# A change to a kernel

A Trainium2 kernel in Tile for eight cores. Each change is traced through the code before it is run; then its result is given, and at the end why.

## The inputs

From the reference program:

~~~python
kernel_name = 'mk_seq_preln_d2_jaxref_r8_88d67a'
~~~

The reference program's inputs, by name, type and shape, before any split over the cores:

~~~text
L0_attn_x: bfloat16 [16, 256, 128]
L0_attn_Wqkv: bfloat16 [1536, 128]
L0_attn_Wo: bfloat16 [128, 512]
L0_ffn_W1: bfloat16 [8, 128, 512]
L0_ffn_b1: bfloat16 [8, 512]
L0_ffn_W2: bfloat16 [8, 512, 128]
L0_ffn_b2: bfloat16 [8, 128]
L0_ffn_Wr: bfloat16 [128, 8]
L0_ffn_br: bfloat16 [8]
L1_attn_w_attn: bfloat16 [128, 384]
L1_attn_w_proj: bfloat16 [128, 128]
L1_ffn_Wg: bfloat16 [128, 8]
L1_ffn_W1: bfloat16 [8, 128, 256]
L1_ffn_W2: bfloat16 [8, 256, 128]
~~~

## The kernel

This version passes the check below.

~~~python
from contextlib import nullcontext
import numpy as np
import ml_dtypes
import concourse.bass as bass
import concourse.tile as tile
from concourse import mybir
from concourse.replica_groups import get_cc_xor_peer_info
F32 = mybir.dt.float32
F16 = mybir.dt.float16
BF16 = mybir.dt.bfloat16
ALU = mybir.AluOpType
ACT = mybir.ActivationFunctionType
AX = mybir.AxisListType
NEG = -1.0e30
GROUPS = [list(range(8))]
def input_shard_spec():
    return {"L0_attn_x": (("core_a", "core_b", "hbm"), None, None)}
def _pe():
    pos = np.arange(256, dtype=np.float32)[:, None]
    div = np.exp(np.arange(0, 64, 2, dtype=np.float32) * np.float32(-np.log(10000.0) / 64))
    ang = (pos * div).astype(np.float32)
    return np.ascontiguousarray(np.stack([np.sin(ang), np.cos(ang)], axis=-1).reshape(256, 64).T)
def kernel(tc, ins, outs):
    nc = tc.nc
    V, S, G, T = nc.vector, nc.scalar, nc.gpsimd, nc.tensor
    bf = ml_dtypes.bfloat16
    def const(name, arr):
        return nc.inline_tensor(np.ascontiguousarray(arr), name=name)
    ar = np.arange(128)
    i128 = np.eye(128, dtype=np.float32)
    tri = np.where(ar[:, None] >= ar[None, :], 0.0, NEG)
    c_0 = const("c_0", np.zeros((1, 4096), bf))
    c_i = const("c_i", i128.astype(np.float16))
    c_ib = const("c_ib", i128.astype(bf))
    c_b = const("c_b", np.concatenate([tri, np.concatenate([tri.T[:64, :64]] * 2, 0)], 1).astype(bf))
    pe = _pe()
    pe_hi = pe.astype(np.float16)
    pe_lo = (pe - pe_hi.astype(np.float32)).astype(np.float16)
    i2 = np.concatenate([np.eye(64)] * 2, 1)
    seln = (ar[:, None] % 16 == np.arange(16)[None, :])
    wgeo = np.array([2.0 ** -16] + [2.0 ** -(17 - t) - 2.0 ** -(18 - t) for t in range(2, 17)]) / 8
    c_h = const("c_h", np.concatenate([np.concatenate([i2, i2], 0), np.concatenate([pe_hi, pe_lo], 0), np.ones((128, 128)), seln], 1).astype(np.float16))
    c8 = np.zeros((128, 8, 128), np.float32)
    c8[ar, :, ar] = 8.0 - np.arange(8)[None, :]
    c_8 = const("c_8", c8.reshape(128, 1024).astype(np.float16))
    c_f = const("c_f", np.concatenate([i128, np.concatenate([pe, pe], 0)], 1).astype(np.float32))
    hm4 = ((ar[:, None] // 8) % 4 == np.arange(4)[None, :])
    bm = (ar[:, None] // 8 == (np.arange(144) // 9)[None, :])
    causT = (ar[:, None] % 64 <= np.arange(64)[None, :])
    t16 = (ar % 16)[:, None] + 1.0
    thr0 = 2.0 ** -(17 - t16)
    nsel = seln * (8.0 * wgeo[None, :])
    c_l = const("c_l", np.concatenate([hm4, bm, causT, seln, t16, thr0,
                                       np.broadcast_to(8.0 * wgeo[None, :], (128, 16)),
                                       np.broadcast_to(np.tile(8.0 - np.arange(8), 4)[None, :], (128, 32))], 1).astype(np.float32))
    NL = 4 + 144 + 64 + 16 + 1 + 1 + 16 + 32
    with tc.sbuf_pool(name="cst", bufs=1) as cst, tc.sbuf_pool(name="sb", bufs=1) as sb, \
            tc.sbuf_pool(name="wk", bufs=3) as wk, tc.psum_pool(name="ps", bufs=4) as pp:
        def ps(shape, dt=F32, b=0):
            return pp.tile(shape, dt, name="psb" if b else "psa", tag="psb" if b else "psa")
        x_bf = sb.tile([128, 4, 128], BF16, name="x_bf")
        nc.sync.dma_start(out=x_bf[:].rearrange("p (b u) d -> p b (u d)", b=2),
                          in_=ins["L0_attn_x"][:, :, :].flatten().rearrange("(b p ud) -> p b ud", b=2, p=128))
        idht = cst.tile([128, 128], F16, name="idht")
        nc.scalar.dma_start(out=idht[:], in_=c_i[:, :])
        idbt = cst.tile([128, 128], BF16, name="idbt")
        nc.sync.dma_start(out=idbt[:], in_=c_ib[:, :])
        idh, idb = idht[:], idbt[:]
        wq_raw = sb.tile([128, 3, 4, 128], BF16, name="wq_raw")
        wqv = ins["L0_attn_Wqkv"][:, :].rearrange("(t p n) e -> p t (n e)", t=3, n=4)
        nc.sync.dma_start(out=wq_raw[:, 0:2].rearrange("p t n e -> p t (n e)"), in_=wqv[:, 0:2])
        nc.scalar.dma_start(out=wq_raw[:, 2:3].rearrange("p t n e -> p t (n e)"), in_=wqv[:, 2:3])
        cht = cst.tile([128, 128 + 256 + 128 + 16], F16, name="cht")
        nc.sync.dma_start(out=cht[:], in_=c_h[:, :])
        i2t, pehl, ones_h = cht[:, 0:128], cht[:, 128:384], cht[:, 384:512]
        sel_h = cht[:, 512:528]
        cbt = cst.tile([128, 192], BF16, name="cbt")
        nc.sync.dma_start(out=cbt[:], in_=c_b[:, :])
        t_tri, t_triT = cbt[:, 0:128], cbt[:, 128:192]
        cft = cst.tile([128, 384], F32, name="cft")
        nc.sync.dma_start(out=cft[:], in_=c_f[:, :])
        idf, pef = cft[:, 0:128], cft[:, 128:384]
        wo_raw = sb.tile([128, 512], BF16, name="wo_raw")
        nc.sync.dma_start(out=wo_raw[:], in_=ins["L0_attn_Wo"][:, :])
        wr_bf = sb.tile([128, 8], BF16, name="wr_bf")
        nc.sync.dma_start(out=wr_bf[:], in_=ins["L0_ffn_Wr"][:, :])
        br_bf = sb.tile([128, 8], BF16, name="br_bf")
        nc.sync.dma_start(out=br_bf[:], in_=ins["L0_ffn_br"][:].rearrange("(a b) -> a b", a=1).to_broadcast([128, 8]))
        clt = cst.tile([128, NL], F32, name="clt")
        nc.sync.dma_start(out=clt[:], in_=c_l[:, :])
        c8t = cst.tile([128, 8, 128], F16, name="c8t")
        nc.sync.dma_start(out=c8t[:].rearrange("p e f -> p (e f)"), in_=c_8[:, :])
        b2 = sb.tile([8, 128], BF16, name="b2")
        nc.sync.dma_start(out=b2[:], in_=ins["L0_ffn_b2"][:, :])
        W1r = sb.tile([128, 8, 512], BF16, name="W1r", tag="W1r")
        W10 = sb.tile([128, 8, 512], BF16, name="W10", tag="W10")
        nc.sync.dma_start(out=W10[0:1].rearrange("p e f -> p (e f)"), in_=c_0[:, :])
        nc.sync.dma_start(out=W1r[0:1].rearrange("p e f -> p (e f)"), in_=ins["L0_ffn_b1"][:, :].flatten().rearrange("(a b) -> a b", a=1))
        W1 = sb.tile([128, 8, 512], F16, name="W1")
        W2 = sb.tile([128, 8, 4, 128], BF16, name="W2")
        for q in range(4):
            es = slice(2 * q, 2 * q + 2)
            nc.sync.dma_start(out=W1r[1:128, es], in_=ins["L0_ffn_W1"][es, 1:128].rearrange("e d f -> d e f"))
            nc.sync.dma_start(out=W10[1:128, es], in_=ins["L0_ffn_W1"][es, 0:1, :].rearrange("e d f -> d e f").to_broadcast([127, 2, 512]))
            nc.sync.dma_start(out=W2[:, es].rearrange("p e c d -> p e (c d)"),
                              in_=ins["L0_ffn_W2"][es].rearrange("e (f c) d -> f e (c d)", c=4))
        wa = sb.tile([128, 384], BF16, name="wa")
        nc.sync.dma_start(out=wa[:], in_=ins["L1_attn_w_attn"][:, :])
        wp = sb.tile([128, 128], BF16, name="wp")
        nc.sync.dma_start(out=wp[:], in_=ins["L1_attn_w_proj"][:, :])
        wg_bf = sb.tile([128, 8], BF16, name="wg_bf")
        nc.sync.dma_start(out=wg_bf[:], in_=ins["L1_ffn_Wg"][:, :])
        t_hm, t_bm, t_causT = clt[:, 0:4], clt[:, 4:148], clt[:, 148:212]
        t_sel, t_t16, t_thr0, t_wgeo = clt[:, 212:228], clt[:, 228:229], clt[:, 229:230], clt[:, 230:246]
        t_rev = clt[:, 246:278].rearrange("p (t e) -> p t e", t=4)
        V1 = sb.tile([128, 8, 256], BF16, name="V1w")
        V2 = sb.tile([128, 8, 2, 128], BF16, name="V2w")
        for q in range(2):
            es = slice(4 * q, 4 * q + 4)
            nc.sync.dma_start(out=V1[:, es], in_=ins["L1_ffn_W1"][es].rearrange("e d f -> d e f"))
            nc.sync.dma_start(out=V2[:, es].rearrange("p e c d -> p e (c d)"),
                              in_=ins["L1_ffn_W2"][es].rearrange("e (f c) d -> f e (c d)", c=2))
        nhalf = cst.tile([128, 2], F32, name="nhalf")
        G.memset(nhalf[:], -0.5)
        S.preload_act_table(ACT.Exp)
        warm = cst.tile([128, 512], BF16, name="warm")
        V.memset(warm[:], 0.0)
        pw = ps([128, 512])
        for i in range(8):
            T.matmul(pw[:, :], warm[:, 0:128], warm[:], start=True, stop=True)
        def stats(x, b):
            st = wk.tile([128, 2, 6], F32, name="st")
            mv = wk.tile([128, 2, 2], F32, name="mv")
            rs = wk.tile([128, 2], F32, name="rs")
            for u in range(2):
                V.bn_stats(st[:, u, :], x[:, 2 * b + u, :])
                V.bn_aggr(mv[:, u, :], st[:, u, :])
            add = V.tensor_scalar_add(rs[:], mv[:, :, 1], 1e-5)
            G.tensor_tensor(rs[:], rs[:], nhalf[:], ALU.pow)
            return mv, rs, add
        def layernorm(x, out, b, c0=0, mr=None):
            mv, rs = mr or stats(x, b)[:2]
            for u in range(2):
                V.tensor_scalar(out[:, 2 * b + u, c0:], x[:, 2 * b + u, c0:], mv[:, u, 0:1], rs[:, u:u + 1], ALU.subtract, ALU.mult)
        def natural(dst, b):
            return dst[:, b * 256:(b + 1) * 256].rearrange("d (p u) -> d u p", u=2)
        xn = sb.tile([128, 4, 128], F16, name="xn")
        xnT = sb.tile([128, 512], F16, name="xnT")
        def norm_x(b):
            layernorm(x_bf, xn, b)
            p = ps([128, 2, 128], F16, b)
            for u in range(2):
                T.transpose(p[:, u, :], xn[:, 2 * b + u, :], idh)
            return V.tensor_copy(natural(xnT, b), p[:, :, :])
        norm_x(0)
        WT = sb.tile([128, 3, 8, 64], BF16, name="WT")
        for n in range(4):
            p = ps([128, 3, 128], BF16, n % 2)
            for t in range(3):
                T.transpose(p[:, t, :], wq_raw[:, t, n, :], idb)
            (V.tensor_copy if n == 2 else S.copy)(
                WT[:, :, :, :].rearrange("p c h (a n) -> p n h c a", n=4)[:, n],
                p[:, :, :].rearrange("p t q -> p (t q)").rearrange("p (h c a) -> p h c a", h=8, c=3))
        QT = sb.tile([128, 4, 512], F16, name="QT")
        KT = sb.tile([128, 4, 512], F16, name="KT")
        Va = sb.tile([128, 4, 8, 65], F16, name="Va")
        G.memset(Va[:, :, :, 64:65], 1.0)
        WoT = sb.tile([128, 4, 128], BF16, name="WoT")
        def qk(b):
            cb = slice(b * 256, b * 256 + 256)
            for j2 in range(2):
                for w in range(2):
                    p = ps([128, 2, 256], F32, b)
                    for j in range(2):
                        jj = 2 * j2 + j
                        T.matmul(p[:, j, :], WT[:, w, 2 * jj:2 * jj + 2, :].rearrange("p a b -> p (a b)"), xnT[:, cb], start=(w == 0 or j == 0), stop=(w == 0))
                    if w == 0:
                        V.tensor_tensor(QT[:, 2 * j2:2 * j2 + 2, cb], p[:, :, :], pef.unsqueeze(1).to_broadcast([128, 2, 256]), ALU.add)
                    else:
                        T.matmul(p[:, :, :], i2t, pehl.unsqueeze(1).to_broadcast([128, 2, 256]), start=False, stop=True)
                        S.activation(KT[:, 2 * j2:2 * j2 + 2, cb], p[:, :, :], ACT.Copy, scale=0.125)
        def vproj(b):
            for t in range(2 * b, 2 * b + 2):
                p = ps([128, 8, 64], F32, b)
                T.matmul(p[:, :, :], xnT[:, t * 128:(t + 1) * 128], WT[:, 2, :, :], start=True, stop=True)
                (S.copy if t % 2 else V.tensor_copy)(Va[:, t, :, 0:64], p[:, :, :])
        def wot():
            p = ps([128, 4, 128], BF16)
            for j in range(4):
                T.transpose(p[:, j, :], wo_raw[:, j * 128:(j + 1) * 128], idb)
            S.copy(WoT[:], p[:, :, :])
        for e in range(8):
            G.tensor_tensor(W1[:, e, :], W1r[:, e, :], W10[:, e, :], ALU.subtract)
        def centred(name, w):
            p = ps([128, 8])
            T.matmul(p[:, :], ones_h, w[:], start=True, stop=True)
            f = sb.tile([128, 8], F32, name=name)
            V.scalar_tensor_tensor(f[:], p[:, :], -1.0 / 128, w[:], ALU.mult, ALU.add)
            return f
        x1 = sb.tile([128, 4, 128], F32, name="x1")
        oT = sb.tile([128, 4, 512], F16, name="oT")
        def attn(b, mark=None):
            behind = lambda: tc.issue_after(mark.ins) if mark else nullcontext()
            ob = b * 256
            negm = wk.tile([128, 2, 2, 4], F32, name="negm", bufs=2)
            P0 = wk.tile([128, 8, 128], F16, name="P0", bufs=2)
            P1 = wk.tile([128, 8, 256], F16, name="P1", bufs=2)
            def tile0():
                pa = [ps([128, 4, 128], F32, b), ps([128, 4, 128], F32, b)]
                for par in range(2):
                    T.matmul(pa[par][:, :, :], idb, t_tri.unsqueeze(1).to_broadcast([128, 4, 128]), start=True, stop=False)
                for j in range(4):
                    for par in range(2):
                        r = slice(par * 64, par * 64 + 64)
                        T.matmul(pa[par][:, j, :], QT[r, j, ob:ob + 128], KT[r, j, ob:ob + 128], start=False, stop=(j == 3))
                for par in range(2):
                    V.tensor_reduce(negm[:, 0, par, :], pa[par][:, :, :], AX.X, ALU.max, negate=True)
                    for j in range(4):
                        S.activation(P0[:, 2 * j + par, :], pa[par][:, j, :], ACT.Exp, bias=negm[:, 0, par, j:j + 1])
            def tile1(jj):
                pb = [ps([128, 2, 256], F32, b), ps([128, 2, 256], F32, b)]
                for j2 in range(2):
                    for par in range(2):
                        r = slice(par * 64, par * 64 + 64)
                        T.matmul(pb[par][:, j2, :], QT[r, jj * 2 + j2, ob + 128:ob + 256], KT[r, jj * 2 + j2, ob:ob + 256], start=(j2 == 0), stop=False)
                for par in range(2):
                    T.matmul(pb[par][:, :, 128:256], idb, t_tri.unsqueeze(1).to_broadcast([128, 2, 128]), start=False, stop=True)
                    cut = V.tensor_reduce(negm[:, 1, par, jj * 2:jj * 2 + 2], pb[par][:, :, :], AX.X, ALU.max, negate=True)
                    for j2 in range(2):
                        j = jj * 2 + j2
                        S.activation(P1[:, 2 * j + par, :], pb[par][:, j2, :], ACT.Exp, bias=negm[:, 1, par, j:j + 1])
                return cut
            tile1(0)
            tile0()
            cut = tile1(1)
            with behind():
                vproj(b)
            if b == 0:
                wot()
            PT = []
            for k in range(3):
                pt = ps([128, 8, 128], F16, b)
                for h in range(8):
                    src = P0[:, h, :] if k == 0 else P1[:, h, (k - 1) * 128:k * 128]
                    last = T.transpose(pt[:, h, :], src, idh)
                d = wk.tile([128, 8, 128], F16, name="PT%d" % k, bufs=2)
                with behind():
                    (S.copy if k == 1 else V.tensor_copy)(d[:], pt[:, :, :])
                PT.append(d)
            for qt in range(2):
                o = wk.tile([128, 8, 64], F16, name="o")
                for hh in range(2):
                    po = ps([128, 4, 65], F32, b)
                    for j in range(4):
                        h = hh * 4 + j
                        T.matmul(po[:, j, :], PT[qt][:, h, :], Va[:, 2 * b, h, :], start=True, stop=(qt == 0))
                        if qt == 1:
                            T.matmul(po[:, j, :], PT[2][:, h, :], Va[:, 2 * b + 1, h, :], start=False, stop=True)
                    rl = wk.tile([128, 4], F32, name="rl")
                    V.reciprocal(rl[:], po[:, :, 64])
                    V.tensor_tensor(o[:, hh * 4:hh * 4 + 4, :], po[:, :, 0:64], rl[:].unsqueeze(2).to_broadcast([128, 4, 64]), ALU.mult)
                pt = ps([128, 4, 128], F16, b)
                for j in range(4):
                    T.transpose(pt[:, j, :], o[:, 2 * j:2 * j + 2, :].rearrange("p a b -> p (a b)"), idh)
                V.tensor_copy(oT[:, :, ob + qt * 128:ob + qt * 128 + 128], pt[:, :, :])
            px = ps([128, 2, 128], F32, b)
            for u in range(2):
                for j in range(4):
                    T.matmul(px[:, u, :], natural(oT[:, j, :], b)[:, u, :], WoT[:, j, :], start=(j == 0), stop=(j == 3))
            V.tensor_tensor(x1[:, 2 * b:2 * b + 2, :], px[:, :, :], x_bf[:, 2 * b:2 * b + 2, :], ALU.add)
            return last, cut
        def raw_logits(x, b, w, after=None):
            p = ps([128, 2, 128], F32, b)
            for u in range(2):
                T.transpose(p[:, u, :], x[:, 2 * b + u, :], idf)
            xt = wk.tile([128, 256], F32, name="xt", bufs=2)
            S.copy(xt[:], p[:, :, :].rearrange("p a b -> p (a b)"))
            pl = ps([128, 2, 8], F32, b)
            for u in range(2):
              with tc.issue_after(after.ins) if after else nullcontext():
                end = T.matmul(pl[:, u, :], xt[:, u * 128:(u + 1) * 128], w[:], start=True, stop=True)
            return pl, end
        x1n = sb.tile([128, 4, 128], F16, name="x1n")
        G.memset(x1n[:, :, 0:1], 1.0)
        x2 = sb.tile([128, 4, 128], F32, name="x2")
        gate0 = sb.tile([128, 4], F32, name="gate0")
        gT = sb.tile([8, 512], F16, name="gT")
        def route0(b):
            mv, rs, _ = stats(x1, b)
            pl, _ = raw_logits(x1, b, wr_c)
            layernorm(x1, x1n, b, 1, (mv, rs))
            lg = wk.tile([128, 2, 8], F32, name="lg")
            mx = wk.tile([128, 2], F32, name="mx")
            cf = wk.tile([128, 2, 8], F32, name="cf")
            code = wk.tile([128, 2], F32, name="code")
            bc = lambda a: a.unsqueeze(2).to_broadcast([128, 2, 8])
            for u in range(2):
                V.scalar_tensor_tensor(lg[:, u, :], pl[:, u, :], rs[:, u:u + 1], br_bf[:], ALU.mult, ALU.add)
            V.tensor_reduce(mx[:], lg[:], AX.X, ALU.max)
            for u in range(2):
                V.scalar_tensor_tensor(cf[:, u, :], lg[:, u, :], mx[:, u:u + 1], t_rev[:, 0, :], ALU.is_ge, ALU.mult)
            V.tensor_reduce(code[:], cf[:], AX.X, ALU.max)
            D = wk.tile([128, 2, 8, 128], F16, name="D", bufs=2)
            xm = wk.tile([128, 8, 256], F16, name="xm", bufs=2)
            px = [ps([128, 4, 128], F32, b) for _ in range(4)]
            if b == 0:
                with nullcontext():
                    for i in range(6):
                        T.matmul(px[i % 2][:, :, :], warm[:, 0:128], warm[:], start=True, stop=True)
            for u in range(2):
                mark = V.tensor_scalar(D[:, u], c8t[:], code[:, u:u + 1], None, ALU.is_equal)
            V.tensor_tensor(lg[:], lg[:], bc(mx[:]), ALU.subtract)
            for u in range(2):
                for g in range(2):
                    p = px[2 * u + g]
                    T.matmul(p[:, :, :], x1n[:, 2 * b + u, :], D[:, u, 4 * g:4 * g + 4, :], start=True, stop=True)
                    (S.copy if g else V.tensor_copy)(xm[:, 4 * g:4 * g + 4, u * 128:(u + 1) * 128], p[:, :, :])
            return (lg, code, D, xm), mark
        def ffn0_in(b, lg, code, D, xm):
            bc = lambda a: a.unsqueeze(2).to_broadcast([128, 2, 8])
            h = wk.tile([128, 4, 256], F16, name="h", bufs=2)
            for f2 in range(2):
                p = ps([128, 2, 256], F32, b)
                for f in range(2):
                    for e in range(8):
                        w1c = W1[:, e, :].rearrange("d (f c) -> d c f", c=4)[:, f2 * 2 + f, :]
                        T.matmul(p[:, f, :], w1c, xm[:, e, :], start=(e == 0), stop=(e == 7))
                S.activation(h[:, f2 * 2:f2 * 2 + 2, :], p[:, :, :], ACT.Gelu)
            th = wk.tile([128, 2, 8], F32, name="th")
            S.activation(th[:], lg[:], ACT.Tanh, scale=0.5)
            den = wk.tile([128, 2, 8], F32, name="den")
            V.tensor_scalar(den[:], th[:], -1.0, 1.0, ALU.mult, ALU.add)
            V.reciprocal(den[:], den[:])
            V.scalar_tensor_tensor(den[:], th[:], 1.0, den[:], ALU.add, ALU.mult)
            sm = wk.tile([128, 2], F32, name="sm")
            V.tensor_reduce(sm[:], den[:], AX.X, ALU.add)
            V.reciprocal(gate0[:, 2 * b:2 * b + 2], sm[:])
            return h
        def ffn0_out(b, h, lg, code, D, xm):
            bc = lambda a: a.unsqueeze(2).to_broadcast([128, 2, 8])
            g16 = wk.tile([128, 2, 8], F16, name="g16")
            V.tensor_tensor(g16[:], t_rev[:, 0:2, :], bc(code[:]), ALU.is_equal)
            pg = ps([8, 2, 128], F16, b)
            for u in range(2):
                T.transpose(pg[:, u, :], g16[:, u, :], idh)
            V.tensor_copy(gT[:, b * 256:b * 256 + 256], pg[:, :, :].rearrange("p a b -> p (a b)"))
            Y0 = wk.tile([128, 2, 8, 128], F16, name="Y0", bufs=2)
            for u in range(2):
                for g in range(2):
                    py = ps([128, 4, 128], F32, b)
                    for c in range(4):
                        T.matmul(py[:, :, :], h[:, c, u * 128:(u + 1) * 128], W2[:, 4 * g:4 * g + 4, c, :], start=(c == 0), stop=(c == 3))
                    (S.copy if g else V.tensor_copy)(Y0[:, u, 4 * g:4 * g + 4, :], py[:, :, :])
            px = ps([128, 2, 128], F32, b)
            for u in range(2):
                t = 2 * b + u
                T.matmul(px[:, u, :], gT[:, t * 128:(t + 1) * 128], b2[:], start=True, stop=False)
                for e in range(8):
                    end = T.matmul(px[:, u, :], D[:, u, e, :], Y0[:, u, e, :], start=False, stop=(e == 7))
            for u in range(2):
                t = 2 * b + u
                V.scalar_tensor_tensor(x2[:, t, :], px[:, u, :], gate0[:, t:t + 1], x1[:, t, :], ALU.mult, ALU.add)
            return end
        x2n = sb.tile([128, 4, 128], F16, name="x2n")
        x2T = sb.tile([128, 512], F16, name="x2T")
        x3 = sb.tile([128, 4, 128], F32, name="x3")
        lqT = sb.tile([128, 512], F16, name="lqT")
        lkT = sb.tile([128, 512], F16, name="lkT")
        qm = sb.tile([128, 4, 512], F16, name="qm")
        lv = sb.tile([128, 4, 16, 2, 9], F16, name="lv")
        G.memset(lv[:].rearrange("p t h c j -> p (t h c j)"), 0.0)
        for c in range(2):
            G.memset(lv[64 * c:64 * c + 64, :, :, c, 8], 1.0)
        kvm = sb.tile([128, 2, 4, 144], F16, name="kvm")
        G.memset(kvm[:, :, 0, :], 0.0)
        yT = sb.tile([128, 512], F16, name="yT")
        def spin(out, n, after):
            with tc.issue_after(after.ins):
                for _ in range(n):
                    T.matmul(out, warm[:, 0:out.shape[0]], warm[:, 0:out.shape[1]], start=True, stop=True)
        def elu1(out, p, n):
            e_ = wk.tile([128, n], F32, name="elu_e%d" % n)
            r_ = wk.tile([128, n], F32, name="elu_r%d" % n)
            last = S.activation(e_[:], p, ACT.Exp)
            S.activation(r_[:], p, ACT.Relu)
            V.scalar_tensor_tensor(out, e_[:], 1.0, r_[:], ALU.min, ALU.add)
            return last
        def lattn_qkv(b):
            cb = slice(b * 256, b * 256 + 256)
            layernorm(x2, x2n, b)
            p = ps([128, 2, 128], F16, b)
            for u in range(2):
                tr = T.transpose(p[:, u, :], x2n[:, 2 * b + u, :], idh)
            V.tensor_copy(natural(x2T, b), p[:, :, :])
            pq = ps([128, 2, 256], F32, b)
            if b:
                spin(pq[:].rearrange("p a b -> p (a b)"), 2, tr)
            for k in range(2):
                T.matmul(pq[:, k, :], wa[:, k * 128:(k + 1) * 128], x2T[:, cb], start=True, stop=True)
            elu1(lkT[:, cb], pq[:, 1, :], 256)
            last = elu1(lqT[:, cb], pq[:, 0, :], 256)
            for i in range(4):
                if i % 2 and not b:
                    S.activation(qm[:, i, cb], lqT[:, cb], ACT.Copy, scale=t_hm[:, i:i + 1])
                else:
                    cut = V.tensor_scalar(qm[:, i, cb], lqT[:, cb], t_hm[:, i:i + 1], None, ALU.mult)
            t0 = 2 * b
            pv = ps([128, 2, 128], F32, b)
            for u in range(2):
                mm = T.matmul(pv[:, u, :], x2T[:, (t0 + u) * 128:(t0 + u + 1) * 128], wa[:, 256:384], start=True, stop=True)
            for c in range(2):
                r = slice(64 * c, 64 * c + 64)
                (S.copy if c else V.tensor_copy)(lv[r, t0:t0 + 2, :, c, 0:8], pv[r].rearrange("p u (h j) -> p u h j", j=8))
            return last, mm, cut
        def lattn_state(b):
            t0 = 2 * b
            p = ps([128, 2, 128], F16, b)
            for u in range(2):
                kt = T.transpose(p[:, u, :], lkT[:, (t0 + u) * 128:(t0 + u + 1) * 128], idh)
            lk = wk.tile([128, 2, 128], F16, name="lk", bufs=2)
            S.copy(lk[:], p[:, :, :])
            pst = ps([128, 3, 144], F32, b)
            for n in range(3):
                for m in range(n + 1):
                    mm = T.matmul(pst[:, n, :].rearrange("p (h j) -> p h j", j=9), lk[:, m // 2, :], lv[:, t0 + m // 2, :, m % 2, :], start=(m == 0), stop=(m == n))
            return V.tensor_tensor(kvm[:, b, 1:4, :], pst[:, :, :], t_bm.unsqueeze(1).to_broadcast([128, 3, 144]), ALU.mult), kt
        def lattn_scores(b, ng):
            t0 = 2 * b
            pg = [ps([128, 2, 4, 64], F32, b) for _ in range(4)]
            for g in range(ng):
                T.matmul(pg[g][:, :, :, :].rearrange("p u i q -> p (u i) q"), idb, t_triT.unsqueeze(1).to_broadcast([128, 8, 64]), start=True, stop=False)
            for g in range(4):
                r = slice(32 * g, 32 * g + 32)
                for u in range(2):
                    for c in range(2):
                        k0 = (t0 + u) * 128 + 64 * c
                        end = T.matmul(pg[g][64 * c:64 * c + 64, u], lkT[r, k0:k0 + 64], qm[r, :, k0:k0 + 64], start=(g >= ng), stop=(g >= ng or u == 1), tile_position=(32 * g, 64 * c))
            sT = wk.tile([128, 4, 2, 4, 64], F16, name="sT", bufs=2)
            for g in range(4):
                if g < ng:
                    S.activation(sT[:, g], pg[g][:, :, :, :], ACT.Relu)
                else:
                    V.tensor_tensor(sT[:, g].rearrange("p u i q -> p (u i) q"), pg[g][:, :, :, :].rearrange("p u i q -> p (u i) q"), t_causT.unsqueeze(1).to_broadcast([128, 8, 64]), ALU.mult)
            return sT, end
        def lattn_out(b, sT, after=None):
            cb = slice(b * 256, b * 256 + 256)
            t0 = 2 * b
            y = wk.tile([64, 2, 2, 16, 8], F16, name="ly", bufs=2)
            for u in range(2):
                py = ps([64, 16, 2, 9], F32, b)
                if b and u == 0:
                    spin(py[:].rearrange("p h c j -> p (h c j)"), 4, after)
                with tc.issue_after(end.ins) if u else nullcontext(), tc.issue_after(after.ins) if u and after and not b else nullcontext():
                    for c in range(2):
                        k0 = (t0 + u) * 128 + 64 * c
                        T.matmul(py[:, :, c, :], lqT[:, k0:k0 + 64], kvm[:, b, 2 * u + c, :].rearrange("p (h j) -> p h j", j=9), start=(c == 0), stop=False)
                    for h in range(16):
                        end = T.matmul(py[:, h, :, :], sT[:, h // 4, u, h % 4, :], lv[:, t0 + u, h, :, :], start=False, stop=(h == 15))
                rl = wk.tile([64, 16, 2], F32, name="rl2")
                with tc.issue_after(y_.ins) if u else nullcontext():
                    V.tensor_scalar_add(rl[:], py[:, :, :, 8], 1e-6)
                    V.reciprocal(rl[:], rl[:])
                    y_ = V.tensor_tensor(y[:, u].rearrange("p c h j -> p h c j"), py[:, :, :, 0:8], rl[:].unsqueeze(3).to_broadcast([64, 16, 2, 8]), ALU.mult)
            pt = ps([128, 2, 2, 64], F16, b)
            for u in range(2):
                for c in range(2):
                    tr = T.transpose(pt[:, u, c, :], y[:, u, c].rearrange("p h j -> p (h j)"), idh[0:64, 0:64])
            (V.tensor_copy if b else S.copy)(yT[:, cb], pt[:, :, :, :].rearrange("p u c q -> p (u c q)"))
            px = ps([128, 2, 128], F32, b)
            if b:
                spin(px[:].rearrange("p a b -> p (a b)"), 2, tr)
            for u in range(2):
                fin = T.matmul(px[:, u, :], natural(yT, b)[:, u, :], wp[:], start=True, stop=True)
            V.tensor_tensor(x3[:, 2 * b:2 * b + 2, :], px[:, :, :], x2[:, 2 * b:2 * b + 2, :], ALU.add)
            return end, fin, y_
        qk(0)
        last, cut = attn(0)
        with tc.issue_after(cut.ins):
            norm_x(1)
        wr_c = centred("wr_c", wr_bf)
        r0, mark = route0(0)
        with tc.issue_after(last.ins):
            qk(1)
            attn(1, mark)
        wg_c = centred("wg_c", wg_bf)
        r1, _ = route0(1)
        h0 = ffn0_in(0, *r0)
        ffn0_out(0, h0, *r0)
        h1 = ffn0_in(1, *r1)
        lattn_qkv(0)
        lattn_state(0)
        end = ffn0_out(1, h1, *r1)
        last, mm, done = lattn_qkv(1)
        with tc.issue_after(end.ins):
            sT0, _ = lattn_scores(0, 4)
        _, kt = lattn_state(1)
        sT1, end = lattn_scores(1, 2)
        with tc.issue_after(mm.ins), tc.issue_after(done.ins):
            lattn_out(0, sT0, kt)
        x3n = sb.tile([128, 4, 128], F16, name="x3n")
        pr = sb.tile([128, 4, 8], F32, name="pr")
        prep = sb.tile([128, 512], F32, name="prep")
        vals = sb.tile([128, 512], F32, name="vals")
        def route1_max(pl, rs, after):
            mx = wk.tile([128, 2], F32, name="r1mx")
            with tc.issue_after(after.ins):
                V.tensor_reduce(mx[:], pl[:, :, :], AX.X, ALU.max, negate=True)
                end = V.tensor_tensor(mx[:], mx[:], rs[:], ALU.mult)
            return mx, end
        def route1_exp(b, rs, pl, mx):
            ex = wk.tile([128, 2, 8], F32, name="ex")
            sm = wk.tile([128, 2], F32, name="sm1")
            for u in range(2):
                end = S.activation(ex[:, u, :], pl[:, u, :], ACT.Exp, bias=mx[:, u:u + 1], scale=rs[:, u:u + 1], accum_out=sm[:, u:u + 1])
            return ex, sm, end
        def route1_probs(ex, sm):
            V.reciprocal(sm[:], sm[:])
            pp_ = wk.tile([128, 2, 8, 16], F32, name="pp_")
            for u in range(2):
                end = V.tensor_scalar(pp_[:, u], ex[:, u, :].unsqueeze(2).to_broadcast([128, 8, 16]), sm[:, u:u + 1], None, ALU.mult)
            return pp_, end
        def route1_send(b, pp_):
            p = ps([128, 2, 128], F32, b)
            for u in range(2):
                T.transpose(p[:, u, :], pp_[:, u].rearrange("p a b -> p (a b)"), idf)
            done = V.tensor_copy(prep[:, b * 256:b * 256 + 256], p[:, :, :].rearrange("p a b -> p (a b)"))
            with tc.issue_after(done.ins):
                V.tensor_copy(pr[:, 2 * b:2 * b + 2, :], pp_[:, :, :, 0])
            return done
        def ffn1_in(b, mv, rs):
            layernorm(x3, x3n, b, 0, (mv, rs))
            p = ps([128, 2, 128], F16, b)
            for u in range(2):
                T.transpose(p[:, u, :], x3n[:, 2 * b + u, :], idh)
            x3h = sb.tile([128, 256], F16, name="x3h%d" % b)
            (V.tensor_copy if b else S.copy)(x3h[:], p[:, :, :].rearrange("p a b -> p (a b)"))
            return x3h
        hs, pys = {}, {}
        def ffn1_h(k):
            p = bk_h[k % 4][:].rearrange("p (f n) -> p f n", f=2)
            for f in range(2):
                T.matmul(p[:, f, :], V1[:, k % 8, :].rearrange("d (f c) -> d c f", c=2)[:, f, :], x3h[k // 8][:], start=True, stop=True)
            hs[k] = wk.tile([128, 2, 256], F16, name="h1", bufs=4)
            S.activation(hs[k][:], p, ACT.Gelu)
        def ffn1_y(k):
            j, e = k // 2, k % 8
            py = bk_y[j % 3][:].rearrange("p (k u d) -> p k u d", k=2, u=2)
            for u in range(2):
                for f in range(2):
                    T.matmul(py[:, k % 2, u, :], hs[k][:, f, u * 128:(u + 1) * 128], V2[:, e, f, :], start=(f == 0), stop=(f == 1))
            if k % 2:
                S.copy(Y1[k // 8][:, e - 1:e + 1], py)
        def ffn1_steps(lo, hi):
            for k in range(lo, hi):
                if k + 2 < 16:
                    ffn1_h(k + 2)
                ffn1_y(k)
        Y1 = [sb.tile([128, 8, 2, 128], F16, name="Y1_%d" % b, tag=("W1r", "QT")[b]) for b in range(2)]
        end, fin, y_ = lattn_out(1, sT1, end)
        with tc.issue_after(end.ins), tc.issue_after(y_.ins):
            mv0, rs0, add = stats(x3, 0)
            pl0, _ = raw_logits(x3, 0, wg_c, fin)
            mx, _ = route1_max(pl0, rs0, y_)
            ex0, sm0, _ = route1_exp(0, rs0, pl0, mx)
            with tc.issue_after(fin.ins):
                x30 = ffn1_in(0, mv0, rs0)
        mv1, rs1, add = stats(x3, 1)
        pl1, end = raw_logits(x3, 1, wg_c)
        with tc.issue_after(add.ins):
            pp0, done = route1_probs(ex0, sm0)
        mx, done = route1_max(pl1, rs1, done)
        with tc.issue_after(end.ins), tc.issue_after(done.ins):
            route1_send(0, pp0)
        ex1, sm1, last = route1_exp(1, rs1, pl1, mx)
        pp1, _ = route1_probs(ex1, sm1)
        done = route1_send(1, pp1)
        pcs, *ba = [ps([128, 512]) for _ in range(4)]
        with tc.issue_after(done.ins):
            x31 = ffn1_in(1, mv1, rs1)
        x3h = [x30, x31]
        bb = [ps([128, 512], F32, 1) for _ in range(4)]
        bk_h, bk_y = ba[:2] + bb[:2], [ba[2], bb[2], bb[3]]
        with tc.issue_after(last.ins):
            ffn1_h(0)
            ffn1_h(1)
            ffn1_steps(0, 2)
        with tc.collective(replica_groups=GROUPS, shared_outs=[vals[:]], sems=1) as cc:
            (recv,) = cc.sems
            inc = cc.remote_dma_broadcast_einops(vals[:], prep[:], remote_sem=recv, rearrange="R (S t) c -> S (R t) c", sizes={"t": 16})
            cc.wait_inc(recv, inc, acquire=[vals[:]])
        lo = sb.tile([128, 1], F32, name="lo")
        wid = sb.tile([128, 1], F32, name="wid")
        thr = t_thr0
        NR = 5
        nxt = None
        for it in range(NR):
            junk = wk.tile([128, 512], BF16, name="junk")
            cnt = wk.tile([128, 1], F16, name="cnt")
            V.tensor_scalar(junk[:], vals[:], thr, 0.0, ALU.is_ge, ALU.add, accum_out=cnt[:])
            pc = pcs[:, 16 * it:16 * it + 16]
            mm = T.matmul(pc, cnt[:].to_broadcast([128, 128]), sel_h, start=True, stop=True)
            with tc.issue_after(mm.ins):
                ffn1_steps([2, 5, 7, 9, 11][it], [5, 7, 9, 11, 16][it])
            jk = wk.tile([128, 16], F32, name="jk")
            if it == 0:
                V.scalar_tensor_tensor(jk[:], pc, 511.5, t_wgeo, ALU.is_ge, ALU.mult, accum_out=lo[:])
                V.tensor_scalar(wid[:], lo[:], 2.0 ** -16, 1.0 / 17, ALU.max, ALU.mult)
                th_ = wk.tile([128, 1], F32, name="th_")
                V.scalar_tensor_tensor(th_[:], t_t16, wid[:, 0:1], lo[:], ALU.mult, ALU.add)
            else:
                j_ = wk.tile([128, 1], F32, name="j_")
                V.tensor_scalar(jk[:], pc, 511.5, 0.0, ALU.is_ge, ALU.add, accum_out=j_[:])
                if it < NR - 1:
                    th_ = wk.tile([128, 1], F32, name="th_")
                    V.scalar_tensor_tensor(th_[:], j_[:], wid[:, 0:1], nxt[:], ALU.mult, ALU.add)
                lo2 = sb.tile([128, 1], F32, name="lo%d" % it)
                V.scalar_tensor_tensor(lo2[:], j_[:], wid[:, 0:1], lo[:], ALU.mult, ALU.add)
                lo = lo2
                w2_ = sb.tile([128, 1], F32, name="wid%d" % it)
                V.tensor_scalar(w2_[:], wid[:], 1.0 / 17, None, ALU.mult)
                wid = w2_
            thr = th_[:]
            if it < NR - 2:
                nxt = sb.tile([128, 1], F32, name="nxt%d" % it)
                w3_ = wk.tile([128, 1], F32, name="w3_")
                V.tensor_scalar(w3_[:], wid[:], 1.0 / 17, None, ALU.mult)
                V.scalar_tensor_tensor(nxt[:], t_t16, w3_[:, 0:1], lo[:], ALU.mult, ALU.add)
        thra = sb.tile([128, 8], F32, name="thra")
        with tc.collective(replica_groups=GROUPS, shared_outs=[thra[:]], sems=1) as cc:
            (recv,) = cc.sems
            inc = cc.remote_dma_broadcast_einops(thra[:].unsqueeze(2), lo[:], remote_sem=recv, repeat="R p f -> S p R f")
            cc.wait_inc(recv, inc, acquire=[thra[:]])
        sel_ = sb.tile([128, 4, 8], F32, name="sel_")
        key = sb.tile([128, 4, 8], F32, name="key")
        km = sb.tile([128, 4], F32, name="km")
        code1 = sb.tile([128, 4], F32, name="code1")
        w_ = sb.tile([128, 4], F32, name="w_")
        bc4 = lambda a: a.unsqueeze(2).to_broadcast([128, 4, 8])
        V.tensor_tensor(sel_[:], pr[:], thra[:].unsqueeze(1).to_broadcast([128, 4, 8]), ALU.is_ge)
        V.scalar_tensor_tensor(key[:], sel_[:], 2.0 ** -40, pr[:], ALU.add, ALU.mult)
        V.tensor_reduce(km[:], key[:], AX.X, ALU.max)
        V.tensor_tensor(sel_[:], key[:], bc4(km[:]), ALU.is_ge)
        V.tensor_tensor(key[:], sel_[:], t_rev, ALU.mult)
        V.tensor_reduce(code1[:], key[:], AX.X, ALU.max)
        ob_ = sb.tile([128, 4, 128], BF16, name="ob_")
        every = sb.tile([128, 2, 8, 256], BF16, name="every")
        ov = outs[0][:, :, :].flatten().rearrange("(r b p ud) -> p r b ud", r=8, b=2, p=128)
        dg = sb.tile([128, 4, 8, 128], F16, name="dg", tag="W10")
        ob2 = lambda b: ob_[:, 2 * b:2 * b + 2, :].rearrange("p a b -> p (a b)")
        px = {}
        def pick(t, eng=V, parts=1):
            n = 8 // parts
            for e in range(0, 8, n):
                eng.tensor_scalar(dg[:, t, e:e + n], c8t[:, e:e + n], code1[:, t:t + 1], None, ALU.is_equal)
            px[t] = ps([128, 128], F32, t // 2)
            for e in range(8):
                T.matmul(px[t], dg[:, t, e, :], Y1[t // 2][:, e, t % 2, :], start=(e == 0), stop=(e == 7))
        def finish(t):
            return V.scalar_tensor_tensor(ob_[:, t, :], px[t], w_[:, t:t + 1], x3[:, t, :], ALU.mult, ALU.add)
        pick(0)
        pick(1)
        V.tensor_tensor(sel_[:], sel_[:], pr[:], ALU.mult)
        V.tensor_reduce(w_[:], sel_[:], AX.X, ALU.max)
        pick(2)
        fin = finish(0)
        with tc.issue_after(fin.ins):
            pick(3)
        finish(1)
        finish(2)
        finish(3)
        with tc.collective(replica_groups=GROUPS, shared_outs=[every[:]], sems=4) as cc:
            for arm in tc.SwitchCoreId([mybir.EngineType.Pool, mybir.EngineType.SP], n=128):
                rank = arm.logical % 8
                if rank:
                    to = get_cc_xor_peer_info(arm.logical, rank)
                    for b, u, n in ((0, 0, 1), (0, 1, 1), (1, 0, 2)):
                        cc.remote_dma(every[:, b, rank, 128 * u:128 * (u + n)], ob_[:, 2 * b + u:2 * b + u + n, :].rearrange("p a b -> p (a b)"),
                                      remote_sem=cc.sems[2 * b + (rank > 5)], pid=to.peer_pid,
                                      routing_id=to.peer_routing_id, dma_engine_mask=to.peer_dma_mask)
                else:
                    cc.wait_entry_barrier(synchronizes=[])
                    for b in range(2):
                        nc.sync.dma_start(out=ov[:, 0, b, :], in_=ob2(b))
                        for g, rs in enumerate((range(1, 6), range(6, 8))):
                            inc = sum(get_cc_xor_peer_info(arm.logical + r, r).peer_dma_mask.bit_count() for r in rs)
                            cc.wait_inc(cc.sems[2 * b + g], inc * (2 - b), acquire=[every[:, b, rs[0]:rs[-1] + 1]])
                            nc.sync.dma_start(out=ov[:, rs[0]:rs[-1] + 1, b, :], in_=every[:, b, rs[0]:rs[-1] + 1, :])
~~~

## The check

Each version is built for the chip and then run in the instruction-level simulator with its race detector on. The run must end, and the outputs must be finite and agree with the reference within bounds. A version can fail by a data race, a semaphore race, a deadlock, NaN or inf, wrong values, a read of memory that it has not written, or a refusal by the build. The simulator fills memory that was never written with NaN and refuses most reads of bytes that still belong to an earlier tile. Tile gives a tile its slot at its first write; tiles of one tag take their slots in the order in which the code first writes them, while other ready work may be reordered; a deadlock over slots is found when the kernel is built.

## Change 1, to the kernel above

~~~diff
--- before.py
+++ after.py
@@ -659,8 +659,12 @@
             return V.scalar_tensor_tensor(ob_[:, t, :], px[t], w_[:, t:t + 1], x3[:, t, :], ALU.mult, ALU.add)
         pick(0)
         pick(1)
-        V.tensor_tensor(sel_[:], sel_[:], pr[:], ALU.mult)
-        V.tensor_reduce(w_[:], sel_[:], AX.X, ALU.max)
+        wp = sb.tile([128, 4, 8], F32, name="wp")
+        P = nc.gpsimd
+        P.tensor_tensor(wp[:], sel_[:], pr[:], ALU.mult)
+        P.tensor_tensor(wp[:, :, 0:4], wp[:, :, 0:4], wp[:, :, 4:8], ALU.max)
+        P.tensor_tensor(wp[:, :, 0:2], wp[:, :, 0:2], wp[:, :, 2:4], ALU.max)
+        P.tensor_tensor(w_[:].unsqueeze(2), wp[:, :, 0:1], wp[:, :, 1:2], ALU.max)
         pick(2)
         fin = finish(0)
         with tc.issue_after(fin.ins):
~~~

### Trace

1. There is one hunk, between `pick(1)` and `pick(2)`.
 - Two Vector lines go: `V.tensor_tensor(sel_[:], sel_[:], pr[:], ALU.mult)` and the reduce into `w_`.
 - A new tile `wp` of [128, 4, 8] F32 comes from pool `sb` (bufs=1) under the name "wp". It takes 128 bytes per partition.
 - `P = nc.gpsimd` is an alias, followed by four Pool `tensor_tensor` instructions: a multiply into `wp`, two in-place folds, and one max into `w_`.
 - No PSUM bank, explicit semaphore or loop changes.

2. Does the Python name clash? `wp` was the projection weight, `wp = sb.tile([128, 128], BF16, name="wp")`. It is read inside `lattn_out` by `T.matmul(px[:, u, :], natural(yT, b)[:, u, :], wp[:], ...)`. The closure resolves `wp` when it is called. The calls are `lattn_out(0, sT0, kt)` and `lattn_out(1, sT1, end)`, both traced well before the rebinding, so they see the weight. The first assignment also precedes both calls, so the variable is bound. `P` is otherwise unused; `P0` and `P1` are separate names. No later line reads `wp` as a weight.

3. Does the tile tag clash? The default tag follows the name, so both tiles share tag "wp" with one slot. The old tile is 128 x 2 = 256 bytes and the new one is 4 x 8 x 4 = 128 bytes, so the slot does not grow.
 The first tile's first write is its DMA; the second's is the Pool multiply. That multiply must wait for the old tile's release, which depends on the four matmuls (u = 0, 1 for b = 0, 1).
 Can those matmuls wait on the multiply? They need `yT`, `px` and the old weight, all upstream of `x3`. The multiply needs `sel_` and `pr`, which derive from `x3` through `route1_send`. The edge runs forward only, so there is no slot cycle. The later read of `wp` bytes finds the new tile.

4. Are the operands legal on Pool? `sel_`, `pr`, `wp` and `w_` are all SBUF F32, so the rule in the Trainium skill, "PSUM — Partial Sum Buffer", that GpSimd cannot touch PSUM is met. The multiply and max are ordinary elementwise operations; "GPSIMD Engine Reference" names add, mul and max there as slower on GPSIMD, not as absent. Shapes are [128,4,8], [128,4,4], [128,4,2], and last [128,4,1] for output and both inputs. `w_[:].unsqueeze(2)` turns [128,4] into [128,4,1]. Starts are multiples of 4 bytes.

5. Do the in-place folds read overwritten data? Fold one writes columns 0:4 while reading 0:4 at identical addresses and the disjoint 4:8. Element 0 becomes max(0, 4), element 3 becomes max(3, 7). Fold two writes 0:2 from 0:2 and 2:4; column 0 then covers 0, 2, 4, 6 and column 1 covers 1, 3, 5, 7. The last max gives all eight. For t = 0, 1 or 3 the offset is 8t and rows do not mix. The value equals the removed reduction, with the same F32 product.

6. Are successive Pool instructions ordered? The skill page on GPSIMD warns about stale reads when partitions belong to another core. Here each core reads the partitions it wrote itself, and Tile also tracks each RAW on `wp`. The first Pool read of `sel_` follows the Vector `is_ge` write through a tracked cross-engine dependency.

7. Who else used the in-place `sel_`? After the hunk nothing reads `sel_`; `code1` was already derived through `key`. The multiply now leaves `sel_` intact, which harms nothing.

8. Is `w_` ready for `finish`? `finish(t)` reads `w_[:, t:t + 1]` on Vector. The whole of `w_` is written by the last Pool max, traced before `finish(0)`, so the RAW edge becomes a wait. `pick(3)` sits behind `fin.ins`; it needs only `code1` and a "psb" bank, and no Pool instruction waits on it. No cycle.

9. Can the last collective's Pool arm block the new instructions? The arm's `cc.remote_dma` reads `ob_`, which is written by `finish`, which reads `w_`. The switch therefore depends on the Pool max and must follow it. The earlier collective that fills `thra` ends with `acquire=[thra[:]]`, and `sel_` derives from it, so the new multiply comes after. The internals of the collective builder are not printed.

10. No fault was found. The riskiest access is the first Pool write into the reused "wp" slot. It is closed by the data chain from `lattn_out` through `x3` and `pr`, plus the tracked release of the old tile. The forecast is a pass, with unchanged values.

Verdict before the run: it passes the check (chance of passing: 90 in 100).

### Result

The version was refused by the build.

~~~text
AssertionError: tensor_tensor on nc.gpsimd: max with in0 dt.float32, in1 dt.float32 and out dt.float32 has no Pool-engine datapath: with a floating-point out the Pool engine runs only pow, or add, subtract and mult on floating-point inputs (neuron-cc: NCC_IBIR766 "the Pool engine only supports pow/add/subtract/mult for float TensorTensor", or NCC_IXCG966 / NCC_IXCG083 when in0 is a 32- or 64-bit integer); use nc.vector.tensor_tensor
~~~

## Trying a fix

The build refuses a `tensor_tensor` on `nc.gpsimd` that takes max with in0, in1 and out all float32. With a floating-point output the Pool engine runs only pow, or add, subtract and mult on floating-point inputs. The change added four Pool instructions on F32 tiles: the multiply into `wp` is permitted, and three use `ALU.max`. The first of these, the fold of `wp[:, :, 4:8]` into `wp[:, :, 0:4]`, is reached first; the fold to `0:2` and the write of `w_` have the same slip. A repair can take the maximum on another engine, and must still fill all four columns of `w_`. Vector has the removed line's reduce, which can read `wp` in one instruction. Folding with add on Pool would count a probability twice where two keys tie.

~~~diff
--- before.py
+++ after.py
@@ -663,7 +663,5 @@
         P = nc.gpsimd
         P.tensor_tensor(wp[:], sel_[:], pr[:], ALU.mult)
-        P.tensor_tensor(wp[:, :, 0:4], wp[:, :, 0:4], wp[:, :, 4:8], ALU.max)
-        P.tensor_tensor(wp[:, :, 0:2], wp[:, :, 0:2], wp[:, :, 2:4], ALU.max)
-        P.tensor_tensor(w_[:].unsqueeze(2), wp[:, :, 0:1], wp[:, :, 1:2], ALU.max)
+        V.tensor_reduce(w_[:], wp[:], AX.X, ALU.max)
         pick(2)
         fin = finish(0)
~~~

No float max is left on Pool, and the product stays there, as the change intended. The reduce reads [128, 4, 8] and writes [128, 4], as before the change, so the values stay. The new crossing from Pool to Vector through `wp` is a tracked dependency. The refusal may have hidden a fault in the reused "wp" slot, but its last weight reads lie upstream of `x3` and `pr`, and 128 bytes fit in 256. That leaves little risk. Chance of passing: 94 in 100.

The patched version passed the check.

The pass confirms that the Pool multiply builds, that the reused "wp" slot raises no deadlock, and that the outputs agree with the reference in the simulator; the patched version was not run on a chip. The patch cures the fault. It gives up the part of the change that took the maximum off Vector: the reduce is there again, and it now waits for the Pool multiply. No other Pool line needs mending.

## Why change 1 failed

The refusal itself supplies the deciding rule: Pool's floating-point `tensor_tensor` accepts a short list of operators, and a maximum is not on it. The floating-point output is part of the rule; shape and slot play no part in it.

Before the change, these lines were protected by their engine, since both the multiply and the reduce were issued on `V`. The kernel's own Pool `tensor_tensor` calls stay within the list: `ALU.subtract` in forming `W1` and `ALU.pow` in `stats`.

On a chip. The build refuses this version, so no program exists and nothing reaches a chip.

The trace in hindsight. Step 4 went wrong. It wrote that "the multiply and max are ordinary elementwise operations" and that the GPSIMD page names "add, mul and max there as slower on GPSIMD, not as absent". The row it used, "Elementwise add/mul/max on a tile", recommends VectorE; it is not a list of what the Pool engine accepts. Memory, dtype, shape and alignment were checked, but the operator was assumed legal.

The printed kernel gave a hint, not the rule: its Pool `tensor_tensor` calls use only `ALU.subtract` and `ALU.pow`, so `ALU.max` was a new operator for that engine.

Step 10 then called the reused "wp" slot the riskiest access; the new operator was the greater risk. The patched version keeps that slot and its first Pool write, and its pass bears out step 3. The fold arithmetic in step 5 is correct, but the instructions cannot be built. Step 8 was also too narrow, without bearing on the refusal: `pick(3)` reads `c8t` and `Y1` as well as `code1`, and the last collective's sends do wait on it, through `finish(3)` and `ob_`.

To carry over. When floating-point `tensor_tensor` work moves from `nc.vector` to `nc.gpsimd`, check each operator against what Pool accepts (pow, or add, subtract and mult), as well as memory, dtype and shape; a floating-point `max` fold cannot be built as a Pool `tensor_tensor`, and Vector can take it.
